# A change to a kernel

A Trainium2 kernel in raw Bass. Each change is traced through the code before it is run; then its result is given, and at the end why.

## The inputs

From the reference program:

~~~python
kernel_name = 'mk_flamingo_gated_d2_seqx_r8_8e7300'
~~~

The reference program's inputs, by name, type and shape:

~~~text
x: float32 [64, 64, 128]
ctx_1024: float32 [64, 64, 128]
g_xattn: float32 [2]
g_ffn: float32 [2]
L0_xattn_Wq: float32 [128, 128]
L0_xattn_bq: float32 [128]
L0_xattn_Wk: float32 [128, 128]
L0_xattn_bk: float32 [128]
L0_xattn_Wv: float32 [128, 128]
L0_xattn_bv: float32 [128]
L0_xattn_Wff: float32 [128, 128]
L0_xattn_bff: float32 [128]
L0_ffn_W_up: float32 [64, 1024]
L0_ffn_A_up: float32 [64, 64, 32]
L0_ffn_B_up: float32 [64, 64, 32]
L0_ffn_scale_up: float32 [1]
L0_ffn_bias_up: float32 [4096]
L0_ffn_W_down: float32 [64, 4096]
L0_ffn_A_down: float32 [64, 32, 64]
L0_ffn_B_down: float32 [64, 32, 64]
L0_ffn_scale_down: float32 [1]
L0_ffn_bias_down: float32 [1024]
L1_xattn_Wq: float32 [128, 128]
L1_xattn_bq: float32 [128]
L1_xattn_Wk: float32 [128, 128]
L1_xattn_bk: float32 [128]
L1_xattn_Wv: float32 [128, 128]
L1_xattn_bv: float32 [128]
L1_ffn_Wg: float32 [4, 128]
L1_ffn_bg: float32 [4]
L1_ffn_Wi: float32 [512, 128]
L1_ffn_Wo: float32 [128, 512]
L1_ffn_A: float32 [4, 4, 128]
L1_ffn_B: float32 [4, 512, 4]
~~~

## The kernel

This version passes the check below. Parts that the changes do not touch are left out, as marked.

~~~python
from contextlib import ExitStack
import concourse.bass as bass
from concourse import mybir
F32 = mybir.dt.float32
BF16 = mybir.dt.bfloat16
U32 = mybir.dt.uint32
I32 = mybir.dt.int32
ALU = mybir.AluOpType
ACT = mybir.ActivationFunctionType
AX_X = mybir.AxisListType.X
ROWS, D = 4096, 128
TILES = ROWS // 128
CHUNK = 4
W = CHUNK * D
CHUNKS = TILES // CHUNK
EXPERTS = 64
EPS = 1e-5
NEWTON = 3
SCALE = float(D) ** -0.5
HIDDEN, FC = 512, 4
LORA_E, LORA_R = 4, 4
LR = LORA_E * LORA_R
PROJ = LORA_E + LR
# ... lines 24 to 28 left out
def flamingo_kernel(nc, x_in, ctx_in, consts, gates, rows, cols, attn_w, w_up_router, w_down_router,
                    a_up, b_up, a_down, b_down, bias_up, bias_down, wi_t, wo_t, wg_a, lora_b, out):
    with ExitStack() as ctx:
        def sb(name, n, dt=F32, p=128):
            return ctx.enter_context(nc.sbuf_tensor(name, [p, n], dt))
        def sem(name):
            return ctx.enter_context(nc.semaphore(name))
        banks = ctx.enter_context(nc.psum_tensor("banks", [128, 8, 512], F32))
        x_res = sb("x_res", TILES * D)
        region_h = sb("region_h", 16384)
        region_a = sb("region_a", 16384)
        region_t = sb("region_t", 4096)
        region_x = sb("region_x", 4096)
        region_r = sb("region_r", 4096)
        const = sb("const", 472)
        gate = sb("gate", 6)
        tgate = sb("tgate", 4)
        row_c = sb("row_c", 260)
        col_c = sb("col_c", 5)
        w_att = sb("w_att", 7 * 128)
        w_vff = sb("w_vff", 128)
        bias_x = sb("bias_x", 2 * 128)
        shared = sb("shared", 1024)
        prob_up = sb("prob_up", 256)
        bup = sb("bup", 64)
# ... lines 54 to 61 stand in the diff
        rsum = sb("rsum", 2 * CHUNK)
        rinv = sb("rinv", CHUNK)
        v8 = sb("v8", 32)
        ix8 = sb("ix8", 32, U32)
        idx = sb("idx", 8)
        gap = sb("gap", 4)
# ... lines 68 to 75 stand in the diff
        iota = const[:, 384:448]
        tri = const[:, 448:464]
        slot_id = const[:, 464:466]
        sel = const[0:96, 466:469]
        wq = [w_att[:, 0:128], w_att[:, 512:640]]
# ... lines 81 to 93 stand in the diff
        lnT_s = lambda k: step_buf(A, 2048, 2, k)
        kT_s = lambda k: step_buf(A, 3072, 2, k)
        qT_s = lambda k: step_buf(A, 4096, 2, k)
# ... lines 97 to 101 left out
        mln_s = lambda k: step_buf(A, 12288, 2, k)
# ... lines 103 to 110 left out
        lnT_all = region_h[:, 0:4096]
        raw_up = region_h[:, 8192:12288]
        h_all = region_h
# ... lines 114 to 121 left out
        xT = region_x
        x_bd = lambda t: region_r[:, (t % 2) * 1024:(t % 2) * 1024 + 1024]
# ... lines 124 to 128 left out
        wd_bd = region_a[:, 0:8192]
        a_bd = region_a[:, 0:8192]
# ... lines 131 to 137 stand in the diff
        wi_s = H[:, 8192:8704]
        wo_s = H[:, 8704:9216]
        wga_s = H[:, 9216:9236]
# ... lines 141 to 144 left out
        proj = lambda k: H[:, 11008 + (k % 2) * 80:11008 + (k % 2) * 80 + 80]
        T0 = 11264
# ... lines 147 to 150 left out
        r_eq = H[:, T0 + 128:T0 + 192]
        r_rank = H[:, T0 + 192:T0 + 208]
        r_mask = H[:, T0 + 256:T0 + 288]
# ... lines 154 to 161 stand in the diff
        o_sum = lambda k: step_buf(H, 12800, 2, k)
        consts_in, weights_in, small_in = sem("consts_in"), sem("weights_in"), sem("small_in")
        up_raw_in, down_raw_in, router_in = sem("up_raw_in"), sem("down_raw_in"), sem("router_in")
        lora_in, wd_in = sem("lora_in"), sem("wd_in")
        x_in_sem = [sem(f"x_in_{k}") for k in range(CHUNKS)]
        ctx_in_sem = [[sem(f"ctx{L}_in_{i}") for i in range(4)] for L in range(2)]
        names = ("stats ln xb ctxT_pe lnT_pe ctxT lnT k_pe q_pe k q s_pe s_ev sm prob pt_pe pt u_pe u "
                 "o_pe x").split()
        att = [{n: sem(f"att{L}_{n}") for n in names} for L in range(2)]
        gates_ready, ident_b_ready = sem("gates_ready"), sem("ident_b_ready")
        vff_pe, vff_ready, bv_ready, bias_ready = (sem("vff_pe"), sem("vff_ready"), sem("bv_ready"),
                                                   sem("bias_ready"))
        tables_up = sem("tables_up")
        m_stats, m_ln, m_lnT_pe, m_lnT, m_xt = (sem("m_stats"), sem("m_ln"), sem("m_lnT_pe"),
                                                sem("m_lnT"), sem("m_xt"))
        ru = {n: sem(f"ru_{n}") for n in "log_pe log lgT_pe gap egap oh oh_pe ohT_a ohT_d prb pb_pe pb".split()}
        rd = {n: sem(f"rd_{n}") for n in "log_pe log lgT_pe gap egap oh oh_pe ohT_a ohT_d prb pb_pe pb".split()}
        g_pe, g_act, g_dve = sem("g_pe"), sem("g_act"), sem("g_dve")
        xbd_ready, s1_pe, tbd_ready, s2_pe, hb_ready, h_ready = (
            sem("xbd_ready"), sem("s1_pe"), sem("tbd_ready"), sem("s2_pe"), sem("hb_ready"), sem("h_ready"))
        wd_zero, split_act, split_dve, split_pool, split_zero = (
            sem("wd_zero"), sem("split_act"), sem("split_dve"), sem("split_pool"), sem("split_zero"))
# ... lines 184 to 191 stand in the diff
        act_step, dve_step, pool_step = sem("act_step"), sem("dve_step"), sem("pool_step")
        block = ctx.enter_context(nc.Block())
        def steps(lag):
            return range(CHUNKS + lag)
        def here(k):
            return 0 <= k < CHUNKS
        def linker(eng, step_sem):
            count = [0]
            def link(ins):
                count[0] += 1
                ins.then_inc(step_sem, 1)
                eng.wait_ge(step_sem, count[0])
            return link
        @block.sync
        def _(sp):
# ... lines 207 to 246 left out
            for k in range(CHUNKS):
# ... lines 248 to 252 left out
                if k == 3:
                    sp.wait_ge(d1_pe, TILES)
# ... lines 255 to 257 left out
                    for i in range(6):
                        sp.dma_start(lb_raw[i * LR:(i + 1) * LR, :], lora_b).then_inc(lora_in, 16)
            for k in range(CHUNKS):
                sp.wait_ge(ff["y"], k + 1)
                sp.dma_start(out[k * CHUNK:(k + 1) * CHUNK].rearrange("t p d -> p t d"),
                             x_res[:, k * W:(k + 1) * W].rearrange("p (t d) -> p t d", t=CHUNK)
                             ).then_inc(stored, 16)
            sp.wait_ge(stored, 16 * CHUNKS)
# ... lines 266 to 284 stand in the diff
                    xk = x_res[:, k * W:(k + 1) * W].rearrange("p (t d) -> p t d", t=CHUNK)
                    pool.tensor_tensor(xk, xk, spread(bias_x[:, L * 128:(L + 1) * 128], 1, CHUNK),
                                       ALU.add).then_inc(S["xb"], 1)
# ... lines 288 to 291 left out
            def split_steps(tb):
# ... lines 293 to 298 left out
                return [first,
# ... lines 300 to 302 left out
                        lambda: link(pool.tensor_tensor(raw[0:64, :], raw[0:64, :], lo[0:64, :], ALU.subtract)),
                        lambda: link(pool.tensor_copy(lo[0:64, :], raw[0:64, :])),
                        lambda: link(pool.memset(lo[64:128, :], 0.0))]
# ... lines 306 to 341 stand in the diff
                v = dn_part[part].rearrange("p (m x i) -> p m x i", m=64, x=2)
                link(pool.memset(v[0:64, :, 1, :], 0.0))
# ... lines 344 to 346 left out
            for part in range(2):
                pool.wait_ge(split_act, 2 * part + 2)
                v = dn_part[part].rearrange("p (m x i) -> p m x i", m=64, x=2)[64:128, :, 1, :]
                pool.tensor_tensor(raw, raw, v, ALU.subtract).then_inc(split_pool, 1)
# ... lines 351 to 353 left out
            link(pool.memset(v[0:64, :, 1, :], 0.0))
            pool.memset(v[64:128, :, 0, :], 0.0).then_inc(abd_zero, 1)
# ... lines 356 to 381 stand in the diff
            def copy(dst, src):
# ... lines 383 to 391 stand in the diff
                        if k >= 2:
                            act.wait_ge(S["u_pe"], k - 1)
                        copy(pT_s(k), banks[:, 5, :]).then_inc(S["pt"], 1)
                    k = j
                    if here(k):
# ... lines 397 to 399 left out
                        copy(ctxT_s(k), banks[:, 0, :]).then_inc(S["ctxT"], 1)
# ... lines 401 to 413 left out
                    if here(k):
                        act.wait_ge(S["k_pe"], k + 1)
# ... lines 416 to 425 stand in the diff
            act.wait_ge(ru["gap"], 1)
# ... lines 427 to 430 left out
            for u in range(0, 32, 2):
                act.wait_ge(g_pe, u + 1)
                dst = (g_b if u < 16 else g_a)[:, :].rearrange("p (m c) -> p c m", c=64)
# ... lines 434 to 443 stand in the diff
                for x in range(2):
# ... lines 445 to 448 left out
                    copy(v[64 * x:64 * x + 64, :, x, :], raw).then_inc(split_act, 1)
            act.wait_ge(rd["log_pe"], 1)
            copy(logT_dn, banks[:, 6, 0:256]).then_inc(rd["log"], 1)
# ... lines 452 to 457 left out
            for k in range(4):
                for v in range(8):
                    act.wait_ge(da_pe, 8 * k + v + 1)
                    dst = a_bd.rearrange("p (m x s o) -> p o s m x", m=64, x=2, s=2)
                    src = banks[:, v % 4, :].rearrange("p (o s m) -> p o s m", o=4, s=2)
                    copy(dst[0:64, 4 * v:4 * v + 4, :, :, 0], src[0:64]).then_inc(da_act, 1)
                for v in range(0, 8, 2):
                    act.wait_ge(db_pe, 8 * k + v + 1)
                    dst = b_nat.rearrange("p (m s o) -> p o s m", m=64, s=2)
# ... lines 467 to 480 stand in the diff
                        if k >= 1 and fc == 0:
# ... lines 482 to 508 stand in the diff
                                       ALU.mult, ALU.add))
# ... lines 510 to 519 stand in the diff
                    if L == 0:
                        dve.wait_ge(x_in_sem[k], 16)
                    else:
# ... lines 523 to 531 stand in the diff
                        if k >= 2:
                            dve.wait_ge(S["prob"], k - 1)
                        dve.tensor_tensor(sm_s(k).rearrange("p (t m) -> p t m", t=CHUNK),
                                          banks[:, 4, :].rearrange("p (t m) -> p t m", t=CHUNK),
                                          spread(masks[L], 1, CHUNK), ALU.add).then_inc(S["s_ev"], 1)
# ... lines 537 to 541 left out
                        dve.tensor_scalar(negm[:, CHUNK * (k % 2):CHUNK * (k % 2 + 1)], mx[:, :], -SCALE, None,
                                          ALU.mult).then_inc(S["sm"], 1)
# ... lines 544 to 548 left out
                        dve.tensor_copy(lnT_s(k), banks[:, 1, :]).then_inc(S["lnT"], 1)
# ... lines 550 to 563 left out
                    if L == 0 and j == 0:
# ... lines 565 to 570 left out
                        dve.tensor_scalar(bias_x[:, 128:256], row_c[:, 128:256], tgate[:, 1:2], None,
                                          ALU.mult).then_inc(bias_ready, 1)
                    k = j - 3
                    if here(k):
# ... lines 575 to 581 left out
                        for i in range(CHUNK):
                            xt = x_res[:, k * W + i * D:k * W + (i + 1) * D]
# ... lines 584 to 609 stand in the diff
                for q in range(4):
# ... lines 611 to 615 left out
                dve.tensor_tensor(gap[:, :], v[:, :, 1], v[:, :, 0], ALU.subtract).then_inc(S["gap"], 1)
# ... lines 617 to 640 left out
            for u in range(1, 32, 2):
                dve.wait_ge(g_pe, u + 1)
                dst = (g_b if u < 16 else g_a)[:, :].rearrange("p (m c) -> p c m", c=64)
# ... lines 644 to 648 left out
            for j in range(TILES + 1):
# ... lines 650 to 662 left out
                if t >= 0:
                    dve.wait_ge(s2_pe, t + 1)
                    dve.scalar_tensor_tensor(
                        h_all[:, t * 512:(t + 1) * 512].rearrange("p (m c) -> p m c", c=64),
                        banks[:, 3 + t % 3, :].rearrange("p (m c) -> p m c", c=64), gate[:, 4:5],
                        spread(bup[:, :], 1, 8), ALU.mult, ALU.add).then_inc(hb_ready, 1)
            raw = raw_dn[0:64, :].rearrange("p (m i) -> p m i", m=64)
            for part in range(2):
                dve.wait_ge(split_act, 2 * part + 1)
                v = dn_part[part].rearrange("p (m x i) -> p m x i", m=64, x=2)[0:64, :, 0, :]
                dve.tensor_tensor(raw, raw, v, ALU.subtract).then_inc(split_dve, 1)
# ... lines 674 to 677 left out
                            banks[:, 1, :].rearrange("p (q s m) -> p q s m", q=4, s=2)).then_inc(rd["ohT_d"], 1)
# ... lines 679 to 684 stand in the diff
                for v in range(8):
                    dve.wait_ge(da_pe, 8 * k + v + 1)
                    dst = a_bd.rearrange("p (m x s o) -> p o s m x", m=64, x=2, s=2)
                    src = banks[:, v % 4, :].rearrange("p (o s m) -> p o s m", o=4, s=2)
                    dve.tensor_copy(dst[64:128, 4 * v:4 * v + 4, :, :, 1], src[64:128]).then_inc(da_dve, 1)
                for v in range(1, 8, 2):
                    dve.wait_ge(db_pe, 8 * k + v + 1)
                    dst = b_nat.rearrange("p (m s o) -> p o s m", m=64, s=2)
                    src = banks[:, v % 4, :].rearrange("p (o s m) -> p o s m", o=4, s=2)
                    dve.tensor_copy(dst[:, 4 * v:4 * v + 4, :, :], src).then_inc(db_dve, 1)
                for j in range(9):
                    t = 8 * k + j
                    if j < 8:
                        dve.wait_ge(d1_pe, t + 1)
                        if t >= 2:
                            dve.wait_ge(d2_pe, t - 1)
                        for c in range(2):
                            part = slice(64 * c, 64 * c + 64)
                            ins = dve.tensor_tensor(
                                u_bd(t).rearrange("p (m c o) -> p m c o", m=16, c=2)[part, :, c, :],
                                banks[part, 4 + t % 2, :].rearrange("p (m o) -> p m o", m=16),
                                spread(prob_dn[part, t * 16:(t + 1) * 16], 2, 32), ALU.mult)
                        ins.then_inc(ubd_ready, 1)
# ... lines 708 to 726 stand in the diff
            link(dve.tensor_tensor(lb_raw, lb_raw, lb_hi, ALU.subtract))
            link(dve.tensor_copy(lb_mid, lb_raw))
            link(dve.tensor_tensor(lb_raw, lb_raw, lb_mid, ALU.subtract))
            link(dve.tensor_scalar(lb_part, lb_raw, sel[:, 2:3], None, ALU.mult))
            link(dve.scalar_tensor_tensor(lb_part, lb_mid, sel[:, 1:2], lb_part, ALU.mult, ALU.add))
            dve.scalar_tensor_tensor(lb_part, lb_hi, sel[:, 0:1], lb_part, ALU.mult, ALU.add).then_inc(ff["lb"], 1)
            def f_stats(k):
# ... lines 734 to 743 stand in the diff
                        if k >= 1 and fc == 0:
                            dve.wait_ge(ff["o_pe"], k)
                        dve.tensor_scalar(h2_s[:, fc * W:(fc + 1) * W], banks[:, 2 + (FC * k + fc) % 3, :],
                                          0.0, None, ALU.max).then_inc(ff["h2"], 1)
# ... lines 748 to 750 left out
                if here(k):
                    dve.wait_ge(ff["proj_pe"], k + 1)
# ... lines 753 to 756 left out
                    dve.tensor_copy(pk[:, :, LORA_E:PROJ], pp[:, :, LORA_E:PROJ]).then_inc(ff["proj"], 1)
                    dve.wait_ge(ff["proj"], k + 1)
                    lg = pk[:, :, 0:LORA_E]
                    low = pk[:, :, LORA_E:PROJ].rearrange("p t (e r) -> p t e r", e=LORA_E)
# ... lines 761 to 763 left out
                    dve.tensor_tensor(e3(r_sh), lg, spread(r_max, 2, LORA_E), ALU.subtract).then_inc(ff["exp_in"], 1)
# ... lines 765 to 780 left out
                    dve.tensor_tensor(l_low[:, 64:128], l_low[:, 64:128], l_low[:, 0:64],
                                      ALU.subtract).then_inc(ff["low"], 1)
                    dve.wait_ge(ff["exp"], k + 1)
# ... lines 784 to 787 left out
                    link(dve.tensor_reduce(r_wr.rearrange("p (t s) -> p t s", s=2),
                                           r_pick.rearrange("p (t s e) -> p t s e", s=2, e=LORA_E), AX_X, ALU.add))
# ... lines 790 to 796 stand in the diff
                        for i in range(CHUNK):
                            xt = x_res[:, k * W + i * D:k * W + (i + 1) * D]
                            ins = dve.scalar_tensor_tensor(xt, banks[:, 5 + s, i * D:(i + 1) * D],
# ... lines 800 to 805 left out
        def _(pe):
            def tiles4(fn):
                for i in range(CHUNK):
                    ins = fn(slice(i * D, (i + 1) * D))
                return ins
            def transpose4(bank, src):
# ... lines 812 to 818 stand in the diff
                        pe.wait_ge(S["q"], k + 1)
# ... lines 820 to 830 left out
                    if here(k):
                        pe.wait_ge(ctx_in_sem[L][k % 4], 16 * (k // 4 + 1))
                        if k == 0:
# ... lines 834 to 839 stand in the diff
                            pe.wait_ge(S["lnT"], k)
                        transpose4(1, ln_s(k)).then_inc(S["lnT_pe"], 1)
                    if L == 0 and j == 0:
# ... lines 843 to 855 left out
                    if here(k):
# ... lines 857 to 859 left out
                        pe.matmul(banks[:, 2, :], wk[L], ctxT_s(k), start=True, stop=True).then_inc(S["k_pe"], 1)
                        pe.wait_ge(S["lnT"], k + 1)
                        if k >= 1:
                            pe.wait_ge(S["q"], k)
                        pe.matmul(banks[:, 3, :], wq[L], lnT_s(k), start=True, stop=True).then_inc(S["q_pe"], 1)
                    k = j - 3
                    if here(k):
# ... lines 867 to 870 left out
                        if k >= 1:
# ... lines 872 to 883 stand in the diff
            for r in range(8):
# ... lines 885 to 924 left out
            for j in range(TILES + 1):
                t = j
                if t < TILES:
# ... lines 928 to 935 left out
                    ins.then_inc(s1_pe, 1)
                t = j - 1
                if t >= 0:
                    pe.wait_ge(tbd_ready, t + 1)
                    if t >= 3:
                        pe.wait_ge(hb_ready, t - 2)
# ... lines 942 to 945 left out
                                        t_bd(t)[:, m * 128:(m + 1) * 128], start=True, stop=True)
# ... lines 947 to 953 stand in the diff
                                start=(c == 0), stop=(c == 63))
# ... lines 955 to 989 left out
            for k in range(4):
# ... lines 991 to 1010 left out
                for j in range(9):
# ... lines 1012 to 1026 left out
                    if j >= 1:
# ... lines 1028 to 1030 left out
                        pe.wait_ge(ubd_ready, t + 1)
                        if t >= 2:
                            pe.wait_ge(y_ev, t - 1)
# ... lines 1034 to 1040 left out
                                                    start=(s == 0), stop=(s == 1))
                        ins.then_inc(d2_pe, 1)
# ... lines 1043 to 1056 stand in the diff
                    def slot0(fc):
                        n = FC * k + fc
                        f = slice(fc * 128, (fc + 1) * 128)
                        if n >= 3:
                            pe.wait_ge(ff["h2"], n - 2)
                        pe.matmul(banks[:, 2 + n % 3, :], wi_s[:, f], f_lnT(k), start=True, stop=False)
                        pe.matmul(banks[:, 2 + n % 3, :], lb_part[:, f], lv[:, 0, :], start=False, stop=True,
                                  ).then_inc(ff["z1_pe"], 1)
                    def slot1(fc):
                        n = FC * k + fc
                        f = slice(fc * 128, (fc + 1) * 128)
                        pe.wait_ge(ff["h1"], n + 1)
# ... lines 1069 to 1079 left out
                if here(k):
                    pe.wait_ge(ff["lnT"], k + 1)
                    if k >= 1:
                        pe.wait_ge(ff["proj"], k)
                    for i in range(CHUNK):
                        ins = pe.matmul(banks[:, 7, i * PROJ:(i + 1) * PROJ], f_lnT(k)[:, i * D:(i + 1) * D],
                                        wga_s, start=True, stop=True)
# ... lines 1087 to 1092 stand in the diff
                        hs = h1_s if s == 0 else h2_s
                        pe.wait_ge(ff["h1"] if s == 0 else ff["h2"], FC * (k + 1))
                        for i in range(CHUNK):
                            for fc in range(FC):
                                ins = pe.matmul(banks[:, 5 + s, i * D:(i + 1) * D],
# ... lines 1098 to 1113 stand in the diff
    from concourse import mybir as _mybir
    from concourse.bass_utils import run_bass_kernel_spmd
# ... lines 1116 to 1127 left out
    place = r[:96] // 16
# ... lines 1129 to 1157 left out
    for name, a in arrays.items():
        a = np.ascontiguousarray(a)
        feed[f"in_{name}"] = a
        args.append(nc.dram_tensor(f"in_{name}", a.shape, _mybir.dt.from_np(a.dtype), kind="ExternalInput").ap())
# ... lines 1162 to 1165 left out
~~~

## The check

Each version is built for the chip and then run in the instruction-level simulator with its race detector on. The run must end, and the outputs must be finite and agree with the reference within bounds. A version can fail by a data race, a semaphore race, a deadlock, NaN or inf, wrong values, a read of memory that it has not written, or a refusal by the build. The simulator fills memory that was never written with NaN and refuses most reads of bytes that still belong to an earlier tile.

## Change 1, to the kernel above

~~~diff
--- before.py
+++ after.py
@@ -54,8 +54,9 @@
         bdn = sb("bdn", 32)
         ident_b = sb("ident_b", 128, BF16)
         stat = sb("stat", CHUNK * 6)
-        mv = sb("mv", 2 * CHUNK * 2)
-        rstd = sb("rstd", 2 * CHUNK)
+        mv = sb("mv", CHUNK * 2)
+        rstd = sb("rstd", 4 * CHUNK)
+        shift = sb("shift", 4 * CHUNK)
         mx = sb("mx", CHUNK)
         newton = sb("newton", 2 * CHUNK)
         negm = sb("negm", 2 * CHUNK)
@@ -68,8 +69,7 @@
         egap = sb("egap", 4)
         den = sb("den", 4)
         pr = sb("pr", 8)
-        y_t = sb("y_t", 2 * 128)
-        y_r = sb("y_r", 128)
+        down_scale = sb("down_scale", 1)
         var, half = newton[:, 0:CHUNK], newton[:, CHUNK:2 * CHUNK]
         ident = const[:, 0:128]
         masks = [const[:, 128:256], const[:, 256:384]]
@@ -81,13 +81,15 @@
         wk = [w_att[:, 128:256], w_att[:, 640:768]]
         wff_t, wv0 = w_att[:, 256:384], w_att[:, 384:512]
         wout = [w_vff[:, :], w_att[:, 768:896]]
+        y_t = lambda t: w_att[:, (t % 2) * 128:(t % 2) * 128 + 128]
+        y_r = lambda t: w_att[:, 256 + (t % 2) * 128:256 + (t % 2) * 128 + 128]
         bq = [col_c[:, 0:1], col_c[:, 3:4]]
         bk = [col_c[:, 1:2], col_c[:, 4:5]]
         bv0 = col_c[:, 2:3]
         def step_buf(region, at, n, k):
             return region[:, at + (k % n) * W:at + (k % n) * W + W]
         def ctx_ring(L, k):
-            return step_buf(region_x, 0, 4, k) if L == 0 else step_buf(region_t, 2048, 4, k)
+            return step_buf(region_h, 4096, 4, k) if L == 0 else step_buf(region_t, 2048, 4, k)
         A = region_a
         ctxT_s = lambda k: step_buf(A, 0, 2, k)
         ln_s = lambda k: step_buf(A, 1024, 2, k)
@@ -131,7 +133,7 @@
         b_nat = region_a[:, 8192:12288]
         H = region_h
         f_ln = lambda k: step_buf(H, 0, 2, k)
-        f_lnT = lambda k: step_buf(H, 1024, 2, k)
+        f_lnT = lambda k: step_buf(H, 13824, 3, k)
         h1_s = H[:, 2048:4096]
         h2_s = H[:, 4096:6144]
         lora_T = lambda k: H[0:96, 6144 + (k % 2) * 512:6656 + (k % 2) * 512].bitcast(BF16)
@@ -154,8 +156,8 @@
         r_pick = H[:, T0 + 288:T0 + 320]
         r_sum = H[:, T0 + 320:T0 + 324]
         r_inv = H[:, T0 + 328:T0 + 332]
-        r_w = lambda k: H[:, T0 + 336 + 8 * (k % 2):T0 + 344 + 8 * (k % 2)]
-        r_wr = H[:, T0 + 352:T0 + 360]
+        r_w = lambda k: H[:, T0 + 328 + 8 * (k % 3 + 1):T0 + 336 + 8 * (k % 3 + 1)]
+        r_wr = H[:, T0 + 360:T0 + 368]
         l_low = H[:, T0 + 384:T0 + 512]
         l_rest = H[:, T0 + 512:T0 + 640]
         l_parts = H[:, T0 + 640:T0 + 1024].bitcast(BF16)
@@ -184,8 +186,9 @@
         abd_zero = sem("abd_zero")
         da_pe, da_act, da_dve, db_pe, db_act, db_dve = (sem("da_pe"), sem("da_act"), sem("da_dve"),
                                                         sem("db_pe"), sem("db_act"), sem("db_dve"))
-        d1_pe, ubd_ready, d2_pe, y_ev, x2 = sem("d1_pe"), sem("ubd_ready"), sem("d2_pe"), sem("y_ev"), sem("x2")
-        fnames = ("stats ln lnT_pe lnT proj_pe proj low parts lora_pe lora exp_in exp lb z1_pe z2_pe h1 h2 "
+        d1_pe, ubd_ready, d2_pe = sem("d1_pe"), sem("ubd_ready"), sem("d2_pe")
+        y_ev, y_rows, x2 = sem("y_ev"), sem("y_rows"), sem("x2")
+        fnames = ("hi mid rest stats ln lnT_pe lnT proj_pe proj low parts lora_pe lora exp_in exp lb z1_pe z2_pe h1 h2 "
                   "o_pe y").split()
         ff = {n: sem(f"ff_{n}") for n in fnames}
         stored = sem("stored")
@@ -266,19 +269,9 @@
         @block.gpsimd
         def _(pool):
             link = linker(pool, pool_step)
-            def normalise(dst, k, stats_sem, done_sem):
-                pool.wait_ge(stats_sem, k + 1)
-                for i in range(CHUNK):
-                    j = (k % 2) * CHUNK + i
-                    ins = pool.tensor_scalar(dst[:, i * D:(i + 1) * D], x_res[:, k * W + i * D:k * W + (i + 1) * D],
-                                             mv[:, 2 * j:2 * j + 1], rstd[:, j:j + 1], ALU.subtract, ALU.mult)
-                ins.then_inc(done_sem, 1)
             def attention(L, extra):
                 S = att[L]
                 for k in range(CHUNKS):
-                    if k >= 2:
-                        pool.wait_ge(S["lnT_pe"], k - 1)
-                    normalise(ln_s(k), k, S["stats"], S["ln"])
                     if k == 0:
                         pool.wait_ge(bias_ready, 2)
                     pool.wait_ge(S["ln"], k + 1)
@@ -306,36 +299,14 @@
             work = split_steps(0) + split_steps(1)
             work.append(lambda: link(pool.memset(region_r[:, :], 0.0)))
             work.append(lambda: pool.nop().then_inc(tables_up, 1))
-            link(pool.memset(y_t[:, :], 0.0))
             attention(0, work)
             while work:
                 work.pop(0)()
-            for k in range(CHUNKS):
-                if k >= 2:
-                    pool.wait_ge(m_lnT_pe, k - 1)
-                    pool.wait_ge(m_xt, k - 1)
-                normalise(mln_s(k), k, m_stats, m_ln)
             wd_off = wd_bd.rearrange("p (j x e) -> p j x e", j=64, x=2)
-            pool.wait_ge(m_xt, CHUNKS)
-            for t in range(TILES):
-                if t >= 2:
-                    pool.wait_ge(s1_pe, t - 1)
-                dst = x_bd(t).rearrange("p (n x g i) -> p n x g i", n=4, x=2, g=4)
-                src = xT[:, t * 128:(t + 1) * 128].rearrange("p (n i) -> p n i", n=4)
-                for g in range(4):
-                    for x in range(2):
-                        q = (g // 2) * 2 + x
-                        ins = pool.tensor_copy(dst[32 * g:32 * g + 32, :, x, g, :], src[32 * q:32 * q + 32, :, :])
-                        if (g, x) != (3, 1):
-                            link(ins)
-                ins.then_inc(xbd_ready, 1)
-                pool.wait_ge(xbd_ready, t + 1)
-                if 18 <= t < 26:
-                    pool.wait_ge(s2_pe, TILES // 2)
-                    j0 = (t - 18) * 8
-                    link(pool.memset(wd_off[0:64, j0:j0 + 8, 1, :], 0.0))
-                    pool.memset(wd_off[64:128, j0:j0 + 8, 0, :], 0.0).then_inc(wd_zero, 1)
-                    pool.wait_ge(wd_zero, t - 17)
+            pool.wait_ge(s2_pe, TILES // 2)
+            link(pool.memset(wd_off[0:64, :, 1, :], 0.0))
+            pool.memset(wd_off[64:128, :, 0, :], 0.0).then_inc(wd_zero, 1)
+            pool.wait_ge(wd_zero, 1)
             pool.wait_ge(xbd_ready, TILES)
             pool.wait_ge(s2_pe, TILES)
             for part in range(3):
@@ -356,26 +327,22 @@
             pool.wait_ge(abd_zero, 1)
             pool.wait_ge(split_act, 6)
             pool.memset(region_t[:, 0:2048], 0.0).then_inc(abd_zero, 1)
+            for t in range(TILES):
+                pool.wait_ge(y_rows, t + 1)
+                xt = x_res[:, t * 128:(t + 1) * 128]
+                pool.tensor_tensor(xt, xt, y_r(t), ALU.add).then_inc(x2, 1)
             attention(1, [])
+            rest, low = l_rest, l_low
+            hi, mid = (l_parts.rearrange("p (m six c) -> p m six c", m=2 * CHUNK, six=6)[:, :, i, :] for i in (0, 1))
+            m16 = lambda ap: ap.rearrange("p (m c) -> p m c", c=LR)
             for k in range(CHUNKS):
-                if k >= 2:
-                    pool.wait_ge(ff["lnT_pe"], k - 1)
-                normalise(f_ln(k), k, ff["stats"], ff["ln"])
-                pool.wait_ge(ff["low"], k + 1)
+                pool.wait_ge(ff["hi"], k + 1)
                 if k >= 1:
-                    pool.wait_ge(ff["lora_pe"], k)
-                low = l_low.rearrange("p (v t c) -> p (v t) c", v=2, t=CHUNK)
-                rest = l_rest.rearrange("p (v t c) -> p (v t) c", v=2, t=CHUNK)
-                parts = l_parts.rearrange("p (m six c) -> p m six c", m=2 * CHUNK, six=6)
-                for place in (0, 2, 4):
-                    ins = pool.tensor_copy(parts[:, :, place, :], low)
-                link(ins)
-                link(pool.tensor_tensor(rest, low, parts[:, :, 0, :], ALU.subtract))
-                for place in (1, 3):
-                    ins = pool.tensor_copy(parts[:, :, place, :], rest)
-                link(ins)
-                link(pool.tensor_tensor(rest, rest, parts[:, :, 1, :], ALU.subtract))
-                pool.tensor_copy(parts[:, :, 5, :], rest).then_inc(ff["parts"], 1)
+                    pool.wait_ge(ff["parts"], k)
+                pool.tensor_tensor(m16(rest), m16(low), hi, ALU.subtract).then_inc(ff["rest"], 1)
+                pool.wait_ge(ff["mid"], k + 1)
+                pool.tensor_tensor(m16(rest), m16(rest), mid, ALU.subtract).then_inc(ff["rest"], 1)
+                pool.wait_ge(ff["rest"], 2 * k + 2)
         @block.scalar
         def _(act):
             link = linker(act, act_step)
@@ -383,9 +350,21 @@
                 return act.activation(dst, src, ACT.Copy)
             act.wait_ge(small_in, 48)
             act.activation(tgate[:, :], gate[:, 0:4], ACT.Tanh).then_inc(gates_ready, 1)
+            def normalise(dst, k, lane, stats_sem, done_sem):
+                act.wait_ge(stats_sem, k + 1)
+                for i in range(CHUNK):
+                    j = CHUNK * (2 * lane + k % 2) + i
+                    ins = act.activation(dst[:, i * D:(i + 1) * D], x_res[:, k * W + i * D:k * W + (i + 1) * D],
+                                         ACT.Identity, bias=shift[:, j:j + 1], scale=rstd[:, j:j + 1])
+                ins.then_inc(done_sem, 1)
             def attention(L):
                 S = att[L]
-                for j in steps(3):
+                normalise(ln_s(0), 0, 0, S["stats"], S["ln"])
+                for j in steps(5 if L == 0 else 3):
+                    k = j - 5
+                    if L == 0 and here(k):
+                        act.wait_ge(m_lnT_pe, k + 1)
+                        copy(lnT_all[:, k * W:(k + 1) * W], banks[:, 0, :]).then_inc(m_lnT, 1)
                     k = j - 3
                     if here(k):
                         act.wait_ge(S["pt_pe"], k + 1)
@@ -416,10 +395,18 @@
                         if k >= 2:
                             act.wait_ge(S["s_pe"], k - 1)
                         act.activation(kT_s(k), banks[:, 2, :], ACT.Identity, bias=bk[L]).then_inc(S["k"], 1)
+                    k = j + 1
+                    if here(k):
+                        if k >= 2:
+                            act.wait_ge(S["lnT_pe"], k - 1)
+                        normalise(ln_s(k), k, 0, S["stats"], S["ln"])
+                    k = j - 4
+                    if L == 0 and here(k):
+                        if k >= 2:
+                            act.wait_ge(m_lnT_pe, k - 1)
+                            act.wait_ge(m_xt, k - 1)
+                        normalise(mln_s(k), k, 1, m_stats, m_ln)
             attention(0)
-            for k in range(CHUNKS):
-                act.wait_ge(m_lnT_pe, k + 1)
-                copy(lnT_all[:, k * W:(k + 1) * W], banks[:, k % 2, :]).then_inc(m_lnT, 1)
             act.wait_ge(ru["log_pe"], 1)
             copy(logT_up.rearrange("p (q t n) -> p t q n", q=4, n=4),
                  banks[0:64, 2, :].rearrange("p (t q n) -> p t q n", q=4, n=4)).then_inc(ru["log"], 1)
@@ -434,10 +421,25 @@
                 copy(dst[:, 4 * (u % 16):4 * (u % 16) + 4, :],
                      banks[:, 2 * (u % 4):2 * (u % 4) + 2, :].rearrange("p b (c m) -> p (b c) m", c=2)
                      ).then_inc(g_act, 1)
-            for t in range(TILES):
-                act.wait_ge(hb_ready, t + 1)
-                ht = h_all[:, t * 512:(t + 1) * 512]
-                act.activation(ht, ht, ACT.Gelu).then_inc(h_ready, 1)
+            act.wait_ge(m_xt, CHUNKS)
+            act.wait_ge(tables_up, 1)
+            for j in range(TILES + 2):
+                t = j
+                if t < TILES:
+                    if t >= 2:
+                        act.wait_ge(s1_pe, t - 1)
+                    dst = x_bd(t).rearrange("p (n x g i) -> p n x g i", n=4, x=2, g=4)
+                    src = xT[:, t * 128:(t + 1) * 128].rearrange("p (n i) -> p n i", n=4)
+                    for g in range(4):
+                        for x in range(2):
+                            q = (g // 2) * 2 + x
+                            ins = copy(dst[32 * g:32 * g + 32, :, x, g, :], src[32 * q:32 * q + 32, :, :])
+                    ins.then_inc(xbd_ready, 1)
+                t = j - 2
+                if t >= 0:
+                    act.wait_ge(hb_ready, t + 1)
+                    ht = h_all[:, t * 512:(t + 1) * 512]
+                    act.activation(ht, ht, ACT.Gelu).then_inc(h_ready, 1)
             act.wait_ge(down_raw_in, 64)
             for part in range(3):
                 act.wait_ge(xbd_ready, TILES) if part == 0 else act.wait_ge(s2_pe, TILES)
@@ -467,14 +469,17 @@
                     src = banks[:, v % 4, :].rearrange("p (o s m) -> p o s m", o=4, s=2)
                     copy(dst[:, 4 * v:4 * v + 4, :, :], src).then_inc(db_act, 1)
             attention(1)
-            for j in steps(1):
+            for j in steps(2):
                 k = j
                 if here(k):
+                    if k >= 2:
+                        act.wait_ge(ff["lnT_pe"], k - 1)
+                    normalise(f_ln(k), k, 1, ff["stats"], ff["ln"])
                     act.wait_ge(ff["lnT_pe"], k + 1)
-                    if k >= 2:
-                        act.wait_ge(ff["z2_pe"], FC * (k - 1))
+                    if k >= 3:
+                        act.wait_ge(ff["z2_pe"], FC * (k - 2))
                     copy(f_lnT(k), banks[:, 0, :]).then_inc(ff["lnT"], 1)
-                k = j - 1
+                k = j - 2
                 if here(k):
                     for fc in range(FC):
                         act.wait_ge(ff["z1_pe"], FC * k + fc + 1)
@@ -482,27 +487,46 @@
                             act.wait_ge(ff["o_pe"], k)
                         act.activation(h1_s[:, fc * W:(fc + 1) * W], banks[:, 2 + (FC * k + fc) % 3, :],
                                        ACT.Relu).then_inc(ff["h1"], 1)
+                k = j - 1
+                if here(k):
+                    act.wait_ge(ff["lora_pe"], k + 1)
+                    if k >= 2:
+                        act.wait_ge(ff["z2_pe"], FC * (k - 1))
+                    copy(lora_T(k), banks[0:96, 1, :].bitcast(BF16)).then_inc(ff["lora"], 1)
                 k = j
                 if here(k):
                     act.wait_ge(ff["exp_in"], k + 1)
                     act.activation(r_exp, r_sh, ACT.Exp).then_inc(ff["exp"], 1)
-                    act.wait_ge(ff["lora_pe"], k + 1)
-                    if k >= 2:
-                        act.wait_ge(ff["z2_pe"], FC * (k - 1))
-                    copy(lora_T(k), banks[0:96, 1, :].bitcast(BF16)).then_inc(ff["lora"], 1)
+                    low = l_low.rearrange("p (m c) -> p m c", c=LR)
+                    rest = l_rest.rearrange("p (m c) -> p m c", c=LR)
+                    parts = l_parts.rearrange("p (m six c) -> p m six c", m=2 * CHUNK, six=6)
+                    act.wait_ge(ff["low"], k + 1)
+                    if k >= 1:
+                        act.wait_ge(ff["lora_pe"], k)
+                    copy(parts[:, :, 0, :], low).then_inc(ff["hi"], 1)
+                    copy(parts[:, :, 2, :], low)
+                    copy(parts[:, :, 4, :], low)
+                    act.wait_ge(ff["rest"], 2 * k + 1)
+                    copy(parts[:, :, 1, :], rest).then_inc(ff["mid"], 1)
+                    copy(parts[:, :, 3, :], rest)
+                    act.wait_ge(ff["rest"], 2 * k + 2)
+                    copy(parts[:, :, 5, :], rest).then_inc(ff["parts"], 1)
         @block.vector
         def _(dve):
             link = linker(dve, dve_step)
-            def statistics(k, done):
+            statistics_sems = []
+            def statistics(k, lane, done):
+                if statistics_sems:
+                    dve.wait_ge(*statistics_sems[-1])
                 for i in range(CHUNK):
                     ins = dve.bn_stats(stat[:, 6 * i:6 * i + 6], x_res[:, k * W + i * D:k * W + (i + 1) * D])
                 link(ins)
                 for i in range(CHUNK):
-                    j = (k % 2) * CHUNK + i
-                    ins = dve.bn_aggr(mv[:, 2 * j:2 * j + 2], stat[:, 6 * i:6 * i + 6])
+                    ins = dve.bn_aggr(mv[:, 2 * i:2 * i + 2], stat[:, 6 * i:6 * i + 6])
                 link(ins)
-                m4 = mv[:, 2 * CHUNK * (k % 2):2 * CHUNK * (k % 2 + 1)].rearrange("p (t c) -> p t c", c=2)
-                y = rstd[:, CHUNK * (k % 2):CHUNK * (k % 2 + 1)]
+                m4 = mv[:, :].rearrange("p (t c) -> p t c", c=2)
+                at = CHUNK * (2 * lane + k % 2)
+                y = rstd[:, at:at + CHUNK]
                 link(dve.tensor_scalar(var, m4[:, :, 1], EPS, None, ALU.add))
                 link(dve.tensor_scalar(half.bitcast(I32), var.bitcast(I32), 1, None, ALU.arith_shift_right))
                 link(dve.tensor_scalar(y.bitcast(I32), half.bitcast(I32), -1.0, float(0x5F3759DF),
@@ -510,10 +534,10 @@
                 for i in range(NEWTON):
                     link(dve.scalar_tensor_tensor(half, y, -0.5, y, ALU.mult, ALU.mult))
                     link(dve.tensor_tensor(half, half, var, ALU.mult))
-                    ins = dve.scalar_tensor_tensor(y, half, 1.5, y, ALU.add, ALU.mult)
-                    if i < NEWTON - 1:
-                        link(ins)
-                ins.then_inc(done, 1)
+                    link(dve.scalar_tensor_tensor(y, half, 1.5, y, ALU.add, ALU.mult))
+                dve.scalar_tensor_tensor(shift[:, at:at + CHUNK], m4[:, :, 0], -1.0, y, ALU.mult,
+                                         ALU.mult).then_inc(done, 1)
+                statistics_sems.append((done, k + 1))
             def attention(L):
                 S = att[L]
                 def stats(k):
@@ -523,9 +547,18 @@
                         dve.wait_ge(x2, CHUNK * (k + 1))
                     if k >= 2:
                         dve.wait_ge(S["ln"], k - 1)
-                    statistics(k, S["stats"])
+                    statistics(k, 0, S["stats"])
                 stats(0)
-                for j in steps(3):
+                for j in steps(5 if L == 0 else 3):
+                    k = j - 5
+                    if L == 0 and here(k):
+                        dve.wait_ge(m_ln, k + 1)
+                        for i in range(CHUNK):
+                            t = k * CHUNK + i
+                            ins = dve.transpose(
+                                xT[:, t * 128:(t + 1) * 128].rearrange("p (n b r) -> p b n r", n=4, b=4),
+                                mln_s(k)[:, i * 128:(i + 1) * 128])
+                        ins.then_inc(m_xt, 1)
                     k = j - 2
                     if here(k):
                         dve.wait_ge(S["s_pe"], k + 1)
@@ -584,26 +617,16 @@
                             ins = dve.scalar_tensor_tensor(xt, banks[:, 7, i * D:(i + 1) * D], rinv[:, i:i + 1],
                                                            xt, ALU.mult, ALU.add)
                         ins.then_inc(S["x"], 1)
+                        if L == 0:
+                            dve.wait_ge(S["x"], k + 1)
+                            if k >= 2:
+                                dve.wait_ge(m_ln, k - 1)
+                            statistics(k, 1, m_stats)
             dve.wait_ge(small_in, 48)
             dve.tensor_copy(vff_tmp[:, 0:128], spread(bv0[:, 0], 1, 128)).then_inc(bv_ready, 1)
             dve.wait_ge(consts_in, 16)
             dve.tensor_copy(ident_b[:, :], ident).then_inc(ident_b_ready, 1)
             attention(0)
-            def m_statistics(k):
-                dve.wait_ge(att[0]["x"], k + 1)
-                if k >= 2:
-                    dve.wait_ge(m_ln, k - 1)
-                statistics(k, m_stats)
-            m_statistics(0)
-            for k in range(CHUNKS):
-                if here(k + 1):
-                    m_statistics(k + 1)
-                dve.wait_ge(m_ln, k + 1)
-                for i in range(CHUNK):
-                    t = k * CHUNK + i
-                    ins = dve.transpose(xT[:, t * 128:(t + 1) * 128].rearrange("p (n b r) -> p b n r", n=4, b=4),
-                                        mln_s(k)[:, i * 128:(i + 1) * 128])
-                ins.then_inc(m_xt, 1)
             def route(S, lg, log_bank, oh, copies):
                 dve.wait_ge(S["lgT_pe"], 1)
                 link(dve.tensor_copy(lg, banks[:, log_bank, 0:256]))
@@ -679,6 +702,8 @@
             dve.wait_ge(rd["pb_pe"], 1)
             dve.tensor_copy(prob_dn.rearrange("p (m g) -> p g m", g=8),
                             banks[:, 2, :].rearrange("p (g m) -> p g m", g=8)).then_inc(rd["pb"], 1)
+            dve.tensor_tensor(down_scale[:, :], gate[:, 5:6], tgate[:, 2:3], ALU.mult)
+            link(dve.tensor_scalar(bdn[:, :], bdn[:, :], tgate[:, 2:3], None, ALU.mult))
             dve.wait_ge(abd_zero, 2)
             dve.wait_ge(rd["pb"], 1)
             for k in range(4):
@@ -708,19 +733,17 @@
                     t = 8 * k + j - 1
                     if j >= 1:
                         dve.wait_ge(d2_pe, t + 1)
-                        yt = y_t[:, (t % 2) * 128:(t % 2) * 128 + 128]
+                        if t >= 2:
+                            dve.wait_ge(y_rows, t - 1)
                         bias = spread(bdn[:, :].rearrange("p (r b) -> p r b", b=4), 1, 4)
                         dve.scalar_tensor_tensor(
-                            yt.rearrange("p (b n r) -> p n r b", b=4, n=4)[:, :, :, :],
-                            banks[:, 6 + t % 2, 0:128].rearrange("p (n r b) -> p n r b", n=4, b=4), gate[:, 5:6],
+                            y_t(t).rearrange("p (b n r) -> p n r b", b=4, n=4),
+                            banks[:, 6 + t % 2, 0:128].rearrange("p (n r b) -> p n r b", n=4, b=4), down_scale[:, :],
                             bias, ALU.mult, ALU.add).then_inc(y_ev, 1)
                         dve.wait_ge(y_ev, t + 1)
-                        if t >= 1:
-                            dve.wait_ge(x2, t)
-                        link(dve.transpose(y_r[:, :], yt))
-                        xt = x_res[:, t * 128:(t + 1) * 128]
-                        dve.scalar_tensor_tensor(xt, y_r[:, :], tgate[:, 2:3], xt, ALU.mult,
-                                                 ALU.add).then_inc(x2, 1)
+                        if t >= 2:
+                            dve.wait_ge(x2, t - 1)
+                        dve.transpose(y_r(t), y_t(t)).then_inc(y_rows, 1)
             attention(1)
             dve.wait_ge(lora_in, 16 * 9)
             link(dve.tensor_copy(lb_hi, lb_raw))
@@ -734,10 +757,10 @@
                 dve.wait_ge(att[1]["x"], k + 1)
                 if k >= 2:
                     dve.wait_ge(ff["ln"], k - 1)
-                statistics(k, ff["stats"])
+                statistics(k, 1, ff["stats"])
             f_stats(0)
             for j in steps(2):
-                k = j - 1
+                k = j - 2
                 if here(k):
                     for fc in range(FC):
                         dve.wait_ge(ff["z2_pe"], FC * k + fc + 1)
@@ -790,7 +813,7 @@
                     link(dve.tensor_scalar(r_inv, r_inv, tgate[:, 3:4], None, ALU.mult))
                     link(dve.tensor_tensor(r_w(k).rearrange("p (t s) -> p t s", s=2),
                                            r_wr.rearrange("p (t s) -> p t s", s=2), spread(r_inv, 2, 2), ALU.mult))
-                k = j - 1
+                k = j - 2
                 if here(k):
                     dve.wait_ge(ff["o_pe"], k + 1)
                     for s in range(2):
@@ -812,7 +835,7 @@
                 return tiles4(lambda c: pe.transpose(banks[:, bank, c], src[:, c], ident))
             def attention(L):
                 S = att[L]
-                for j in steps(3):
+                for j in steps(4 if L == 0 else 3):
                     k = j - 2
                     if here(k):
                         pe.wait_ge(S["k"], k + 1)
@@ -834,6 +857,8 @@
                             pe.wait_ge(consts_in, 16)
                         if k >= 1:
                             pe.wait_ge(S["ctxT"], k)
+                        if L == 0 and here(k - 5):
+                            pe.wait_ge(m_lnT, k - 4)
                         transpose4(0, ctx_ring(L, k)).then_inc(S["ctxT_pe"], 1)
                         pe.wait_ge(S["ln"], k + 1)
                         if k >= 1:
@@ -872,12 +897,14 @@
                             pe.wait_ge(S["x"], k)
                         tiles4(lambda c: pe.matmul(banks[:, 7, c], uT_s(k)[:, c], wout[L],
                                                    start=True, stop=True)).then_inc(S["o_pe"], 1)
+                    k = j - 4
+                    if L == 0 and here(k):
+                        pe.wait_ge(m_ln, k + 1)
+                        pe.wait_ge(S["ctxT"], min(j + 1, CHUNKS))
+                        if k >= 1:
+                            pe.wait_ge(m_lnT, k)
+                        transpose4(0, mln_s(k)).then_inc(m_lnT_pe, 1)
             attention(0)
-            for k in range(CHUNKS):
-                pe.wait_ge(m_ln, k + 1)
-                if k >= 2:
-                    pe.wait_ge(m_lnT, k - 1)
-                transpose4(k % 2, mln_s(k)).then_inc(m_lnT_pe, 1)
             pe.wait_ge(m_lnT, CHUNKS)
             pe.wait_ge(router_in, 16 * 7)
             tok = lnT_all.rearrange("p (n r) -> p n r", r=8)
@@ -947,7 +974,7 @@
                     ins.then_inc(s2_pe, 1)
             pe.wait_ge(h_ready, TILES)
             pe.wait_ge(wd_in, 32)
-            pe.wait_ge(wd_zero, 8)
+            pe.wait_ge(wd_zero, 1)
             hp = h_all[:, :].rearrange("p (m c) -> p m c", c=64)
             for c in range(64):
                 ins = pe.matmul(banks[:, 6, 0:256], wd_bd[:, c * 128:(c + 1) * 128], hp[:, :, c],
@@ -1043,14 +1070,14 @@
             attention(1)
             pe.wait_ge(lora_in, 16 * 9)
             pe.wait_ge(ff["lb"], 1)
-            for j in steps(1):
+            for j in steps(2):
                 k = j
                 if here(k):
                     pe.wait_ge(ff["ln"], k + 1)
                     if k >= 1:
                         pe.wait_ge(ff["lnT"], k)
                     transpose4(0, f_ln(k)).then_inc(ff["lnT_pe"], 1)
-                k = j - 1
+                k = j - 2
                 if here(k):
                     pe.wait_ge(ff["lora"], k + 1)
                     lv = lora_T(k).rearrange("p (v m) -> p v m", v=2)
@@ -1087,6 +1114,16 @@
                     ins.then_inc(ff["proj_pe"], 1)
                 k = j - 1
                 if here(k):
+                    pe.wait_ge(ff["parts"], k + 1)
+                    if k >= 1:
+                        pe.wait_ge(ff["lora"], k)
+                    lp = l_parts.rearrange("p (m c) -> p m c", m=2 * CHUNK)
+                    lb = banks[0:96, 1, :].bitcast(BF16).rearrange("p (m c) -> p m c", m=2 * CHUNK)
+                    for m in range(2 * CHUNK):
+                        ins = pe.transpose(lb[:, m, :], lp[:, m, :], ident_b[:, :])
+                    ins.then_inc(ff["lora_pe"], 1)
+                k = j - 2
+                if here(k):
                     if k >= 1:
                         pe.wait_ge(ff["y"], k)
                     for s in range(2):
@@ -1098,16 +1135,6 @@
                                                 hs[:, fc * W + i * D:fc * W + (i + 1) * D],
                                                 wo_s[:, fc * 128:(fc + 1) * 128], start=(fc == 0), stop=(fc == FC - 1))
                     ins.then_inc(ff["o_pe"], 1)
-                k = j
-                if here(k):
-                    pe.wait_ge(ff["parts"], k + 1)
-                    if k >= 1:
-                        pe.wait_ge(ff["lora"], k)
-                    lp = l_parts.rearrange("p (m c) -> p m c", m=2 * CHUNK)
-                    lb = banks[0:96, 1, :].bitcast(BF16).rearrange("p (m c) -> p m c", m=2 * CHUNK)
-                    for m in range(2 * CHUNK):
-                        ins = pe.transpose(lb[:, m, :], lp[:, m, :], ident_b[:, :])
-                    ins.then_inc(ff["lora_pe"], 1)
 def kernel(**inputs):
     import numpy as np
     import concourse.bacc as bacc
~~~

### Trace

1. Hunks in order.
- `mv` halves; `rstd` grows to 16 columns; `shift` is new; `y_t`/`y_r` buffers go; `down_scale` appears.
- `y_t`, `y_r` become slices of `w_att[:, 0:512]`; `ctx_ring(0)` moves to `region_h` 4096:6144.
- `f_lnT` gets three slots at 13824; `r_w` three slots; `r_wr` shifts.
- New semaphores `y_rows`, `hi`, `mid`, `rest`.
- Pool loses `normalise`, the `x_bd` copies and the LoRA copies; it keeps one `wd_off` memset pair, gains the `x2` add, and keeps two LoRA subtractions.
- ACT takes over `normalise`, the `x_bd` copies, the `lnT_all` copies inside attention 0, and six LoRA copies per chunk.
- DVE statistics get lanes and a `shift` output; `xT` transposes move into attention 0; the down scaling is folded.
- PE: mixer transposes move into attention 0 on bank 0; `wd_zero` target is 1; LoRA transposes lag by one, the hidden layer by two.

2. Layout. `f_lnT` covers 13824..15360, after `o_sum` (12800..13824). `r_w` covers T0+336..T0+360, `r_wr` T0+360..T0+368, and `l_low` starts at T0+384, so none of these overlap. `l_rest` is T0+512:640, and `l_parts` starts at T0+640. `lnT_all` is 0:4096 against the ring at 4096:6144. The locations of `raw` and `lo` in the split are in lines left out.

3. Statistics. `mv`, `stat`, `var`, `half` are shared by both lanes. Could a new call overwrite them early? `dve.wait_ge(*statistics_sems[-1])` waits for the previous `shift` write, the last reader of `mv`. A slot such as lane 0, k = 2 waits `S["ln"]` >= 1, so ACT has finished chunk 0. Lane 1 for k = 2 waits `m_ln` >= 1. The identity `x*rstd + (-mean*rstd)` equals the old subtraction and product. Closed.

4. Bank 0 in attention 0. At PE step j = 4 the context transpose k = 4 runs, then `mln` k = 0 waits `S["ctxT"]` >= 5, so ACT has emptied bank 0. At j = 5, `here(0)` makes PE wait `m_lnT` >= 1 before context k = 5 overwrites it. At j = 11, k = 7 waits `ctxT` >= 8 and `m_lnT` >= 7. The bank is properly handed over.

5. Deadlock there? ACT copies `lnT_all` chunk j-5 at step j, needing PE step j-1. That step needs `m_ln` of chunk j-5, set at the end of ACT step j-1, which needs DVE's `m_stats` for j-5 from DVE step j-2. DVE's `xT` transpose of j-5 at step j needs the same ACT step j-1. ACT's `m_xt` >= k-1 at k = j-4 needs chunk j-6, from DVE step j-1. PE's range(12) reaches k = 7 at j = 11, and the ranges of 13 reach j-5 = 7. No cycle appears in the printed waits; the exact place of the next `stats` call is left out.

6. `x_bd` on ACT. ACT waits `tables_up`, set after Pool's linked zeroing of `region_r`, and `m_xt` >= 8. Tile t waits `s1_pe` >= t-1, freeing t-2. The eight copies write distinct blocks. The GELU lags two tiles, and PE's `tbd`/`hb` path needs only `xbd_ready`; closed.

7. Zeroing. `wd_zero` is now incremented once and both Pool and PE wait for 1. The first memset is linked before the second, so one increment covers both. The gate `s2_pe` >= 16 is kept from the old code.

8. Down path. `y_t(t)` waits `y_rows` >= t-1, meaning the transpose of t-2 has read it. `y_r(t)` waits `x2` >= t-1, meaning Pool has added t-2. Pool waits `y_rows` >= t+1. All 128 columns of `y_t` are written by the 4·4·8 pattern, so the removed memset is not needed. `gate5*tgate2` and `bdn*tgate2` reproduce the old scaled sum. Attention 0's weights in `w_att[:, 0:512]` are finished with; layer 1 uses 512 and above.

9. Does ACT's opening `normalise(ln_s(0))` of layer 1 overwrite `a_bd` early? It needs `stats(0)`, which DVE issues after its last `d2_pe` wait at t = 31. PE completes matmuls in program order, as the Trainium skill's TensorE page states, so `a_bd` is finished with. Closed.

10. FF lag. PE step j needs `lora` >= j-1 for chunk j-2, given by ACT step j-1. LoRA transposes of j-1 need `parts` >= j, given at the end of ACT step j-1. ACT's `lora_pe` >= j for `lora_T(j-1)` comes from PE step j, after slots of j-2 whose `h1` ACT gives earlier in its own step. `f_lnT` with three slots waits `z2_pe` >= FC*(k-2), releasing chunk k-3. No cycle.

11. The LoRA split at k = 0. ACT runs `copy(parts[:, :, 0, :], low).then_inc(ff["hi"], 1)`, then places 2 and 4. Pool waits `hi` >= 1 and writes `rest = low - hi`. Does anything overwrite `low` while ACT still copies place 2 or 4? Pool writes only `rest`, so this half closes.

12. The second half. ACT waits `rest` >= 1, then:
`copy(parts[:, :, 1, :], rest).then_inc(ff["mid"], 1)`
`copy(parts[:, :, 3, :], rest)`
Pool, meanwhile:
`pool.wait_ge(ff["mid"], k + 1)`
`pool.tensor_tensor(m16(rest), m16(rest), mid, ALU.subtract).then_inc(ff["rest"], 1)`
Pool's output is `l_rest` itself. Is ACT's place-3 copy finished before that write? `mid` becomes 1 when the place-1 copy completes, and the place-3 copy is the following ACT instruction and carries no increment. Pool's only wait is therefore met before the place-3 copy is known to have read `l_rest`. ACT's next wait, `rest` >= 2, comes after the place-3 copy and orders ACT after Pool, not Pool after the copy.

13. Does another path order them? Pool's other waits for k = 0 are `hi` >= 1 and, afterwards, its own `rest` >= 2. For k >= 1 the `parts` >= k wait concerns the previous chunk. At k = 4 the same pair recurs: `mid` = 5 releases Pool's write while place 3 of chunk 4 is read; at k = 7 with `mid` = 8 likewise. The Trainium skill's architecture page says engines run in parallel and meet only through semaphores, and ACT's FIFO order says nothing to Pool. The read by ACT and the write by Pool of T0+512:T0+640 are unordered on every chunk. `mid` is also a shared read of place 1, which is complete and harmless.

14. Weighing. The buffer moves, the bank 0 sharing and the lagged pipeline close by their waits, apart from left-out lines. The unordered `rest` read and in-place write is present on every schedule, first at k = 0 of the FF stage, and the race detector should report it. Values might also be wrong, but the race is met first. The forecast is a data race on `l_rest`.

Verdict before the run: it fails with a data race (chance of passing: 4 in 100).

### Result

The version failed with a data race.

~~~text
RaceCondition: Single-core race (core 0)
WRITE(region_h) without proper synchronization with prior op READ(region_h) which is Activation instruction #592, but this WRITE is only synchronized with Activation instructions through #591.
Prior Instruction I-1287 : ACT Activation out=[dt.bfloat16@region_h_set+23856:[[32768, 128], [96, 8], [1, 16]]] in=[dt.float32@region_h_set+11776:[[16384, 128], [1, 128]], 0, 1, 0] func=ActivationFunctionType.Copy 
Current Instruction I-321 :  PL TensorTensor wait:S[ff_mid]>=1 out=[dt.float32@region_h_set+11776:[[16384, 128], [1, 128]]] in=[dt.float32@region_h_set+11776:[[16384, 128], [1, 128]], dt.bfloat16@region_h_set+23824:[[32768, 128], [96, 8], [1, 16]]] op=AluOpType.subtract  update:S[ff_rest]++1
~~~

## Trying a fix

Steps 12 and 13 found it: Activation #592 is the place-3 copy (destination 23856), the WRITE is I-321 on `l_rest` (11776), and `mid` certifies only #591. The increment belongs on the place-3 copy, which covers both copies through ACT's order. `hi` needs no such move.

~~~diff
--- before.py
+++ after.py
@@ -508,6 +508,6 @@
                     copy(parts[:, :, 4, :], low)
                     act.wait_ge(ff["rest"], 2 * k + 1)
-                    copy(parts[:, :, 1, :], rest).then_inc(ff["mid"], 1)
-                    copy(parts[:, :, 3, :], rest)
+                    copy(parts[:, :, 1, :], rest)
+                    copy(parts[:, :, 3, :], rest).then_inc(ff["mid"], 1)
                     act.wait_ge(ff["rest"], 2 * k + 2)
                     copy(parts[:, :, 5, :], rest).then_inc(ff["parts"], 1)
~~~

`mid` now rises only after both copies have read `rest`, so Pool's in-place subtraction follows them, and place 1 is complete too. There is still one increment per chunk, so every target holds and no cycle appears. The `hi` copies read only `low`. The remaining risk is a later fault in the feed-forward stage that this race hid, such as a reuse of `l_low` whose wait is likely in left-out lines. A pass is likely. Chance of passing: 86 in 100.

The patched version passed the check.

The pass confirms that one increment per chunk on the place-3 copy orders both reads before Pool's write, in the simulator; the patched version was not run on a chip. This cures the fault and gives up only the overlap of that copy with Pool's second subtraction. The try's "likely in left-out lines" is a guess about `l_low`: printed waits already order its reuse.

## Why change 1 failed

The deciding rule: an in-place write has to wait for the last read of the old value, and an increment vouches for nothing issued after it. It comes from the code and the skill's architecture page. On a chip place 3 could thus receive the new `rest`; that was not run. Before the change Pool did both copies and the subtraction, with `link(ins)` between them.

The trace in hindsight. Step 12 decided it, and step 13 rightly ruled out another ordering path.

Step 1 is wrong that ACT takes over the `lnT_all` copies: ACT made them before the change too, after attention 0, and they only moved inside it.

Step 6 is false in "needs only `xbd_ready`": the printed PE code there waits `tbd_ready` at `t + 1` and, from t = 3, `hb_ready` at `t - 2`.

Step 11 asked whether anything overwrites `low` but tested Pool alone; DVE also writes `l_low`. Printed waits order its next chunk's write after these copies: ACT's `lnT` copy of chunk k + 1 follows them in ACT's FIFO, PE waits `lnT` before the matmuls that increment `proj_pe`, and DVE waits `proj_pe` first, so the step's conclusion holds. Step 9 rested on left-out lines for the last readers of `a_bd`, and step 5 on the unseen place of the next `stats` call.

The patched version keeps everything of the change but the place of the `mid` increment, so its pass settles these doubts for the simulator's check only.

To carry over. When copies and an in-place update that ran on one engine are split across two, check that the overwrite waits for an increment of the last read of the old value, or of something ordered after that read. The first copy whose result the writer needs is not enough while another read is still to come.
